# A change to a kernel

A Trainium2 kernel in Tile. Each change is traced through the code before it is run; then its result is given, and at the end why.

## The inputs

The reference program's inputs, by name, type and shape:

~~~text
x: float32 [8, 512, 256]
ctx_768: float32 [8, 64, 192]
mask_BxS2_bk0: bool [8, 64]
mask_BxS_bf1: bool [8, 512]
mask_BxS2_bf1: bool [8, 64]
L0_xattn_W_q: float32 [256, 512]
L0_xattn_W_k: float32 [192, 512]
L0_xattn_W_v: float32 [192, 512]
L0_xattn_W_o: float32 [512, 256]
L0_xattn_b_o: float32 [256]
L0_ffn_expert_sel: float32 [16, 256]
L0_ffn_keys: float32 [16, 256, 64]
L0_ffn_values: float32 [16, 64, 256]
L0_ffn_route_scale: float32 [1]
L1_xattn_Wq: float32 [256, 128]
L1_xattn_Wk: float32 [192, 128]
L1_xattn_Wv: float32 [192, 256]
L1_xattn_W_film_in: float32 [256, 512]
L1_xattn_b_film_in: float32 [512]
L1_xattn_W_film_out: float32 [256, 512]
L1_xattn_b_film_out: float32 [512]
L1_xattn_g_norm_in: float32 [256]
L1_xattn_b_norm_in: float32 [256]
L1_xattn_g_norm_out: float32 [256]
L1_xattn_b_norm_out: float32 [256]
L1_xattn_g_ffn: float32 [256]
L1_xattn_b_ffn: float32 [256]
L1_xattn_W1: float32 [256, 1024]
L1_xattn_b1: float32 [1024]
L1_xattn_W2: float32 [1024, 256]
L1_xattn_b2: float32 [256]
L1_xattn_log_dt: float32 [256]
L1_xattn_A_re: float32 [256, 64]
L1_xattn_A_im: float32 [256, 64]
L1_xattn_C_re: float32 [256, 64]
L1_xattn_C_im: float32 [256, 64]
L1_xattn_D_skip: float32 [256]
L1_xattn_mod_gate: float32 []
L1_ffn_gate_w: float32 [8, 256]
L1_ffn_ln_gamma: float32 [256]
L1_ffn_ln_beta: float32 [256]
L1_ffn_fc1s: float32 [8, 1024, 256]
L1_ffn_b1s: float32 [8, 1024]
L1_ffn_fc2s: float32 [8, 256, 1024]
L1_ffn_b2s: float32 [8, 256]
~~~

## The kernel

This version passes the check below. Parts that the changes do not touch are left out, as marked.

~~~python
import math
from types import SimpleNamespace
from contextlib import ExitStack
import concourse.bass as bass
import concourse.tile as tile
from concourse import mybir
from concourse._compat import with_exitstack
from concourse.masks import make_identity
F32 = mybir.dt.float32
I32 = mybir.dt.int32
U8 = mybir.dt.uint8
F16 = mybir.dt.float16
# ... lines 13 to 18 left out
P = 128
B, S, D = 8, 512, 256
NT = B * S
TPB = S // P
NTILE = NT // P
SC, DC = 64, 192
H0, H1 = 8, 4
NE0, NE1 = 16, 8
FF = 1024
NF = FF // P
NSTATE = 64
KTOP0 = 4
KTOP1 = 32
CAP = NT // NE1
NQ = CAP // P
ROW = D + NE1
# ... lines 35 to 41 stand in the diff
BUILD_STEPS = 175
ROUND = 12582912.0
INV2PI = 1.0 / (2.0 * math.pi)
PI_A = 6.28125
PI_B = 2.0 * math.pi - PI_A
SIN_MAX = 3.1415925
# ... lines 48 to 50 left out
def xattn_ffn_two_layers(ctx: ExitStack, tc: tile.TileContext, a: dict, out: bass.AP):
    nc = tc.nc
    def pool(stack, name, bufs=1, **kw):
        return stack.enter_context(tc.tile_pool(name=name, bufs=bufs, **kw))
    const = pool(ctx, "const")
    pt = [pool(ctx, "pt%d" % i, 1, space=PSUM) for i in range(2)]
    pm = [pool(ctx, "pm%d" % i, 2, space=PSUM) for i in range(2)]
    po = pool(ctx, "po", 2, space=PSUM)
    small = pool(ctx, "small", 4)
    dram = pool(ctx, "dram", 1, space=DRAM)
    turn = [0]
    def ps_t(i):
        return pt[i].tile([P, 512], F32, name="ps_t")
    def ps_m(i=None):
        if i is None:
            turn[0] += 1
            i = turn[0] % 2
        return pm[i].tile([P, 512], F32, name="ps_m")
    def ps_o():
        return po.tile([P, 512], F32, name="ps_o")
    def load(p, name, src, shape, dtype=F32, eng=None):
        t = p.tile(shape, dtype, name=name)
        (eng or nc.sync).dma_start(t, src)
        return t
    def spread_row(p, name, src, eng=None):
# ... lines 76 to 83 stand in the diff
    midr = mid_x.rearrange("(t p) d -> p t d", p=P)
    tab = dram.tile([NT, ROW], F32, name="tab")
    tabr = tab.rearrange("(t p) d -> p t d", p=P)
    ident = const.tile([P, P], F32, name="ident")
    make_identity(nc, ident)
    ident_h = const.tile([P, P], BF16, name="ident_h")
    nc.vector.tensor_copy(ident_h, ident)
# ... lines 91 to 93 left out
    scores = const.tile([P, NTILE, NE1], F32, name="scores")
    def key_bias(p, src, name):
        m8 = p.tile([P, B * SC], U8, name=name + "_u8")
        nc.scalar.dma_start(m8, src.partition_broadcast(P))
        mb = p.tile([P, B * SC], F32, name=name)
        nc.vector.tensor_scalar(mb, m8, 1.0, FMAX, ALU.subtract, ALU.mult)
        return mb
    def inv_sqrt(dst, var):
        nc.gpsimd.tensor_scalar(dst, var, EPS, None, ALU.add)
        nc.gpsimd.tensor_tensor(dst, dst, bcast(mhalf, dst.shape), ALU.pow)
    class Norm:
        def __init__(self, name, twice=False, scale_only=False):
            self.mv = const.tile([P, NTILE, 2], F32, name="mv_" + name)
            self.rs = const.tile([P, NTILE], F32, name="rs_" + name)
            self.nm = None if scale_only else const.tile([P, NTILE], F32, name="nm_" + name)
            self.r2 = const.tile([P, NTILE], F32, name="r2_" + name) if twice else None
        def rows(self, src, t):
# ... lines 111 to 120 stand in the diff
            if self.r2 is not None:
                r2 = self.r2[:, sl]
                nc.gpsimd.tensor_tensor(r2, self.rs[:, sl], self.rs[:, sl], ALU.mult)
                nc.gpsimd.tensor_tensor(r2, r2, self.mv[:, sl, 1], ALU.mult)
                inv_sqrt(r2, r2)
        def apply(self, dst, src, t):
            nc.scalar.activation(
                dst, src, AF.Identity, bias=self.nm[:, t : t + 1], scale=self.rs[:, t : t + 1]
            )
# ... lines 130 to 146 stand in the diff
            nc.tensor.matmul(ps, lhsT, rhs, start=(i == 0), stop=(i == n - 1))
    center = [const.tile([P, P], F32, name="center%d" % i) for i in range(2)]
    nc.vector.tensor_scalar(center[0], ident, 1.0 / D, None, ALU.subtract)
    nc.gpsimd.memset(center[1], -1.0 / D)
    def centered(w, n):
        for c in range(0, n, 512):
            cols = slice(c, min(c + 512, n))
            pss = []
            for m in range(2):
                ps = ps_m()[:, : cols.stop - c]
                mm(ps, [(center[(k + m) % 2], w[:, k, cols]) for k in range(2)])
                pss.append(ps)
            for m in range(2):
                nc.vector.tensor_copy(w[:, m, cols], pss[m])
    def emit(parts):
        due = []
        for i, (g, n, t0, t1) in enumerate(parts):
            due += [(t0 + (t1 - t0) * (k + 0.5) / n, i) for k in range(n)]
        for _, i in sorted(due):
# ... lines 166 to 177 stand in the diff
                    rhs[:, f, :],
                    start=(f == 0 and j % 2 == 0),
                    stop=(f == NF - 1 and j % 2 == 1),
                )
            yield
        return [v.rearrange("p (i d) -> p i d", i=2) for v in acc]
    eb = pool(ctx, "early_b")
    kblk = eb.tile([P, B, H1, SC], F32, name="kblk")
    nc.gpsimd.memset(kblk, 0.0)
    V1T = eb.tile([P, 2, B * SC], F32, name="V1T")
    sr, sl = ExitStack(), ExitStack()
    fw = pool(sr, "f0_c", side="right")
    xa = pool(sr, "xa", 3, side="right")
    f0t = pool(sr, "f0_t", 2, side="right")
    xs = {}
    xt = pool(sl, "xt", 2)
    xts = {}
    xTr = a["xT"].rearrange("(k p) t -> p k t", p=P)
    def load_x(b):
        xs[b] = xa.tile([P, TPB, D], F32, name="xa")
        nc.sync.dma_start(xs[b], xr[:, tiles(b), :])
    def load_xT(b):
        xts[b] = xt.tile([P, 2, S], F32, name="xT")
        nc.sync.dma_start(xts[b], xTr[:, :, b * S : (b + 1) * S])
    cw = pool(sl, "a0_c")
    M0 = cw.tile([P, 2, B, H0, SC], F32, name="M0")
    VO = cw.tile([P, B, H0 // 2, D], F32, name="VO")
    with ExitStack() as s0:
        wp = pool(s0, "a0_w")
        ctxT = load(wp, "ctxT", a["ctxT"].rearrange("(c p) s -> p c s", c=2), [96, 2, B * SC], eng=nc.scalar)
        wk = load(wp, "wk", a["Wk0"].rearrange("(c p) n -> p c n", c=2), [96, 2, 512], eng=nc.scalar)
        wqT = load(wp, "wqT", a["WqT0"].rearrange("(c p) n -> p c n", p=P), [P, 4, D], eng=nc.scalar)
        wv = load(wp, "wv", a["Wv0"].rearrange("(c p) n -> p c n", c=2), [96, 2, 512])
        wo = load(wp, "wo", a["Wo0"].rearrange("(c p) n -> p c n", p=P), [P, 4, D])
# ... lines 212 to 217 left out
        wk1 = load(wp, "wk1", a["Wk1"].rearrange("(c p) n -> p c n", c=2), [96, 2, P])
        wv1 = load(wp, "wv1", a["Wv1"].rearrange("(c p) n -> p c n", c=2), [96, 2, D])
        keys = load(fw, "keys", a["keys"].rearrange("(k p) n -> p k n", p=P), [P, 2, FF])
        vals = load(fw, "vals", a["vals"].rearrange("(c p) n -> p c n", p=P), [P, NF, D])
        selT = load(fw, "selT", a["selT"].rearrange("(k p) n -> p k n", p=P), [P, 2, NE0])
# ... lines 223 to 232 left out
        for w, dst in ((wk, kT), (wv, vT)):
# ... lines 234 to 254 left out
        ps = ps_m()
# ... lines 256 to 268 left out
        nc.gpsimd.iota(sp_i, [[1, NE0], [0, 64]], base=3 * NE0, channel_multiplier=-1)
        nc.vector.tensor_scalar(sp_i, sp_i, NE0 - 1, None, ALU.bitwise_and)
        nc.vector.tensor_scalar(spread.rearrange("p f n -> p (f n)"), sp_i, 0.0, None, ALU.is_equal)
    def conv_kernel(stack):
        kg = pool(stack, "kg")
        shp = [P, D]
# ... lines 275 to 287 left out
        def ts(o, i0, s1, s2, op0, op1=ALU.bypass, eng=nc.vector):
# ... lines 289 to 384 left out
        def u_part(c):
            n = 64
            d0 = c * n
            shape = [P, n, 16]
# ... lines 389 to 400 left out
            yield from reduced(kts[0].tile(shape, F32, name="k_k"), w)
# ... lines 402 to 416 left out
        def v_part(c):
            n = 32
            d0 = c * n
            shape = [P, n, 32]
# ... lines 421 to 433 left out
            yield from reduced(kts[0].tile(shape, F32, name="k_k"), w)
# ... lines 435 to 442 left out
            src = ps[0:32, :].rearrange("p (d a q) -> p q a d", d=32, q=4)
            for q in range(4):
                nc.vector.tensor_copy(Kt[q * 32 : (q + 1) * 32, :, d0 : d0 + n], src[:, q, :, :])
        def transform():
            FW = []
            for j, name in enumerate(("k_e", "k_w", "k_c", "k_k")):
                FW.append(kts[0].tile([P, 1024], F32, name=name))
# ... lines 450 to 467 left out
    def attend0(b):
        xb, xT = xs[b], xts.pop(b)
# ... lines 470 to 474 left out
        def weights(j):
            ps = ps_m(0)
            mm(
                ps,
                [
                    (xT[:, k, j * P : (j + 1) * P], M0[:, k, b, :, :].rearrange("p h j -> p (h j)"))
# ... lines 481 to 483 left out
            sc = a0t.tile([P, H0, SC], F32, name="sc", bufs=4)
            nc.vector.scalar_tensor_tensor(
                sc,
                ps.rearrange("p (h j) -> p h j", h=H0),
                n_a0.rs[:, b * TPB + j : b * TPB + j + 1],
                bcast(mb0[:, b * SC : (b + 1) * SC].unsqueeze(1), [P, H0, SC]),
# ... lines 490 to 492 left out
            mx = small.tile([P, H0], F32, name="mx0")
            nc.vector.tensor_reduce(mx, sc, AX.X, ALU.max)
            nc.vector.tensor_tensor(sc, sc, bcast(mx.unsqueeze(2), [P, H0, SC]), ALU.subtract)
            nc.scalar.activation(sc, sc, AF.Exp)
            sm = small.tile([P, H0], F32, name="sm0")
            nc.vector.tensor_reduce(sm, sc, AX.X, ALU.add)
            nc.vector.reciprocal(sm, sm)
            nc.gpsimd.tensor_tensor(sc, sc, bcast(sm.unsqueeze(2), [P, H0, SC]), ALU.mult)
            return sc
        def values(j, sc):
            pe = ps_t(0)
            scf = sc.rearrange("p h j -> p (h j)")
            for q in range(4):
                nc.tensor.transpose(pe[:, q * P : (q + 1) * P], scf[:, q * P : (q + 1) * P], ident)
            eT = a0t.tile([P, 4, P], F32, name="eT")
            nc.scalar.copy(eT.rearrange("p q t -> p (q t)"), pe)
            ps = ps_m(0)
            mm(ps[:, :D], [(eT[:, q, :], VO[:, b, q, :]) for q in range(4)])
            nc.vector.tensor_tensor(xb[:, j, :], ps[:, :D], xb[:, j, :], ALU.add)
            n_f0.rows(xb[:, j, :], b * TPB + j)
        scs = {}
        for j in range(TPB + 2):
            if j < TPB:
                scs[j] = weights(j)
                yield
            if j > 1:
                values(j - 2, scs.pop(j - 2))
                yield
        n_f0.close(b)
# ... lines 522 to 528 stand in the diff
            mm(
                psr[:, j * NE0 : (j + 1) * NE0],
                [(xT[:, k, j * P : (j + 1) * P], selT[:, k, :]) for k in range(2)],
            )
        NP = NE0 + 8 - KTOP0
        lg = f0t.tile([P, TPB, NP], F32, name="lg")
        nc.gpsimd.memset(lg[:, :, NE0:NP], PAD)
        rs = n_f0.rs[:, tiles(b)]
        nc.vector.tensor_tensor(
            lg[:, :, 0:NE0],
            psr[:, : TPB * NE0].rearrange("p (j e) -> p j e", j=TPB),
            bcast(rs.unsqueeze(2), [P, TPB, NE0]),
            ALU.mult,
        )
        w = f0t.tile([P, TPB, NE0], F32, name="w")
        nc.scalar.activation(w, lg[:, :, 0:NE0], AF.Sigmoid)
        m8 = f0t.tile([P, TPB, 8], F32, name="m8")
        wrk = f0t.tile([P, TPB, NP], F32, name="wrk")
        for j in range(TPB):
            nc.vector.max(m8[:, j, :], lg[:, j, :])
        nc.vector.memset(m8[:, :, KTOP0:8], PAD)
        for j in range(TPB):
            nc.vector.match_replace(wrk[:, j, :], m8[:, j, :], lg[:, j, :], 2.0 * PAD)
        sel = f0t.tile([P, TPB, NE0], F32, name="sel")
        nc.vector.tensor_tensor(sel, wrk[:, :, 0:NE0], lg[:, :, 0:NE0], ALU.not_equal)
        nc.vector.tensor_tensor(w, w, sel, ALU.mult)
        sm = small.tile([P, TPB], F32, name="sm1")
# ... lines 556 to 558 left out
        nc.vector.scalar_tensor_tensor(sm, sm, rsc, rs, ALU.mult, ALU.mult)
        nc.vector.tensor_tensor(w, w, bcast(sm.unsqueeze(2), [P, TPB, NE0]), ALU.mult)
        w3 = f0t.tile([P, TPB, 3, NE0], BF16, name="w3")
        for i in range(3):
            nc.vector.tensor_copy(w3[:, :, i, :], w)
            if i < 2:
                nc.vector.tensor_tensor(w, w, w3[:, :, i, :], ALU.subtract)
        yield
        pw = pt[1].tile([P, 1024], BF16, name="ps_t")
# ... lines 568 to 571 left out
        wT = f0t.tile([3 * NE0, S], BF16, name="wT")
        nc.scalar.copy(wT, pw[: 3 * NE0, :S])
        routed[b] = xT, wT
    def experts0(b):
        xb = xs[b]
        xT, wT = routed.pop(b)
        def first(f):
            ps = ps_m(1)
            mm(ps, [(keys[:, k, f * P : (f + 1) * P], xT[:, k, :]) for k in range(2)])
            wB = ps_m(1)
            mm(wB, [(spread[:, f, :], wT)])
            h = f0t.tile([P, S], F32, name="hT", bufs=3)
# ... lines 584 to 586 left out
        for i, acc in enumerate((yield from two_layers(first, vals))):
            pair = xb[:, 2 * i : 2 * i + 2, :]
            nc.vector.tensor_tensor(pair, acc, pair, ALU.add)
            for j in (2 * i, 2 * i + 1):
                n_a1.rows(xb[:, j, :], b * TPB + j)
        n_a1.close(b)
        nc.sync.dma_start(midr[:, tiles(b), :], xb)
    build = conv_kernel(sl)
    def staged(b):
        load_x(b)
        yield
    def staged_T(b):
# ... lines 599 to 609 stand in the diff
        nc.vector.tensor_scalar(ns.wq1, ns.wq1, 1.0 / math.sqrt(32.0), None, ALU.mult)
        gate = ns.gate = spread_row(a1c, "gate", a["mod_gate"])
        ns.mb1 = key_bias(a1c, a["mask2"], "mb1")
        tm8 = load(a1c, "tm8", a["tmask"], [P, NTILE], U8)
        ns.tm = a1c.tile([P, NTILE], F32, name="tm")
        nc.vector.tensor_scalar(ns.tm, tm8, 1.0 / H1, None, ALU.mult)
        with ExitStack() as st:
# ... lines 617 to 622 left out
        ns.FX = load(a1c, "FX", a["FX"].rearrange("(j p) k -> p j k", p=P), [P, 2, 1024])
        ns.a1t = pool(s2l, "a1_t", 2)
        ns.cvt = pool(s2l, "cv_t", 2)
    def dense():
        sr.close()
        late = pool(s2r, "late", side="right")
        ns.IW = load(late, "IW", a["IW"].rearrange("(f p) t -> p f t", p=P), [P, 8, 2 * P])
        ns.w1 = load(late, "w1", a["W1"].rearrange("(k p) n -> p k n", p=P), [P, 2, FF])
        ns.w2 = load(late, "w2", a["W2"].rearrange("(c p) n -> p c n", p=P), [P, NF, D])
        ns.gff = load(late, "gff", a["g_ffn"], [P, 2])
        ns.bff = load(late, "bff", a["b_ffn"], [P, 2])
        ns.b1 = load(late, "b1", a["b1"], [P, NF])
        ns.b2 = spread_row(late, "b2", a["b2"])
        ns.gout = spread_row(late, "gout", a["g_out"])
        ns.bout = spread_row(late, "bout", a["b_out"])
        ns.gwT = load(late, "gwT", a["gwT"].rearrange("(k p) n -> p k n", p=P), [P, 2, NE1])
        centered(ns.gwT, NE1)
        ns.f1t = pool(s2r, "f1_t", 2, side="right")
        ns.zt_p = pool(s2r, "z_t", side="right")
    def film_weights(tmp, wname, bname, name, gb=None):
        w = load(ns.a1c, name + "_w", a[wname].rearrange("(k p) n -> p k n", p=P), [P, 2, 2 * D])
# ... lines 644 to 648 left out
        if gb is not None:
            for rows, v in ((slice(0, P), w), (slice(64, 65), brow[64:65].unsqueeze(1))):
                n = rows.stop - rows.start
                s, h = v[:, :, :D], v[:, :, D:]
                g, b_ = (bcast(t[rows].unsqueeze(1), [n, v.shape[1], D]) for t in gb)
                t = tmp.tile([P, 2, D], F32, name=name + "_t")[rows, : v.shape[1]]
# ... lines 655 to 658 left out
    def film(which, b):
        w, brow = ns.films[which]
        ps = ps_m(0)
        mm(ps[0:SC, :], [(V1T[:, k, b * SC : (b + 1) * SC], w[:, k, :]) for k in range(2)])
        F = ns.a1t.tile([65, 2 * D], F32, name="F" + which, bufs=1)
        nc.scalar.copy(F[0:SC, :], ps[0:SC, :])
        nc.gpsimd.tensor_copy(F[64:65, :], brow[64:65, :])
        return F
    xbs, xis, ams = {}, {}, {}
    def attend1(b):
# ... lines 669 to 675 stand in the diff
        nc.scalar.copy(qT, psq)
        yield
        am = ns.a1t.tile([P, TPB, SC], F32, name="am")
        scs = []
        for j in range(TPB):
            ps = ps_m(0)
            mm(
# ... lines 683 to 685 left out
            sc = ns.a1t.tile([P, H1, SC], F32, name="sc1", bufs=5)
            nc.vector.scalar_tensor_tensor(
                sc,
                ps[:, : H1 * SC].rearrange("p (h j) -> p h j", h=H1),
                n_a1.rs[:, b * TPB + j : b * TPB + j + 1],
                bcast(ns.mb1[:, b * SC : (b + 1) * SC].unsqueeze(1), [P, H1, SC]),
# ... lines 692 to 694 left out
            scs.append(sc)
        yield
        for j in range(TPB):
            t = b * TPB + j
            sc = scs[j]
            wrk = ns.a1t.tile([P, H1, SC], F32, name="wrk1", bufs=3)
            top = ns.a1t.tile([P, H1, KTOP1], F32, name="top", bufs=3)
            sm = small.tile([P, H1], F32, name="sm2")
            nmx = small.tile([P, H1], F32, name="nmx")
            for i in range(0, KTOP1, 8):
                for h in range(H1):
                    m8 = top[:, h, i : i + 8]
                    src = sc if i == 0 else wrk
                    nc.vector.max(m8, src[:, h, :])
                    nc.vector.match_replace(wrk[:, h, :], m8, src[:, h, :], -FMAX)
# ... lines 710 to 712 left out
            nc.vector.tensor_tensor(wrk, wrk, sc, ALU.not_equal)
            for h in range(H1):
                nc.scalar.activation(
                    top[:, h, :], top[:, h, :], AF.Exp, bias=nmx[:, h : h + 1], accum_out=sm[:, h : h + 1]
                )
                nc.scalar.activation(sc[:, h, :], sc[:, h, :], AF.Exp, bias=nmx[:, h : h + 1])
# ... lines 719 to 731 left out
        for j in range(TPB):
            t = b * TPB + j
            ps = ps_m(0)
            mm(ps, [(amT[:, j * P : (j + 1) * P], Fin)])
            v = xi[:, j, :]
            n_a1.apply(v, xb[:, j, :], t)
# ... lines 738 to 741 left out
    def convolve(b):
        xb, xi, amT = xbs[b], xis[b], ams.pop(b)
        Fout = film("out", b)
        fold = [ns.cvt.tile([P, 2, D], F32, name="fold%d" % i, bufs=1) for i in range(2)]
        nc.vector.tensor_tensor(fold[0], xi[:, 0:2, :], xi[:, 2:4, :], ALU.add)
        nc.gpsimd.tensor_tensor(fold[1], xi[:, 0:2, :], xi[:, 2:4, :], ALU.subtract)
        yield
        yf = [None] * 8
        for f in range(4):
            ps = ps_m(0)
            for c in range(2):
                mm(
# ... lines 754 to 760 left out
            for o, (kk, op) in enumerate(((Kf8, ALU.subtract), (KfX, ALU.add))):
                t = ns.cvt.tile([P, 2, D], F32, name="t%d" % o)
                nc.vector.tensor_tensor(t, xf, kk[:, f], ALU.mult)
                y = ns.cvt.tile([P, D], F32, name="yf", bufs=10)
# ... lines 765 to 767 left out
        for h in range(2):
            ps = ps_m(0)
            for i, part in enumerate(((0, 1, 6, 7), (4, 5, 2, 3))):
                mm(ps[:, i * D : (i + 1) * D], [(ns.IW[:, f, h * P : (h + 1) * P], yf[f]) for f in part])
            yield
            even = ns.cvt.tile([P, D], F32, name="even")
            nc.scalar.copy(even, ps[:, :D])
            for j, op in ((h, ALU.add), (h + 2, ALU.subtract)):
                t = b * TPB + j
                yv = ns.cvt.tile([P, D], F32, name="yv")
# ... lines 778 to 783 stand in the diff
                nc.vector.tensor_tensor(yv, yv, psf[:, D:], ALU.add)
# ... lines 785 to 866 stand in the diff
        parts += [
            (attend0(b), 10, b, b + 1),
            (route0(b), 3, b + 1.05, b + 1.35),
            (experts0(b), 17, b + 1.5, b + 2.4),
        ]
        if b >= 3:
            parts.append((staged(b), 1, b - 0.5, b - 0.5))
        if b >= 2:
            parts.append((staged_T(b), 1, b - 0.6, b - 0.6))
# ... lines 876 to 1027 stand in the diff
        for q in range(NQ):
            y = yp.tile([P, ROW], F32, name="y")
            nc.gpsimd.indirect_dma_start(
                out=y,
                out_offset=None,
                in_=tab[:, :],
                in_offset=bass.IndirectOffsetOnAxis(ap=idx[:, q : q + 1], axis=0),
            )
            ys.append(y)
# ... lines 1037 to 1060 stand in the diff
                out_offset=bass.IndirectOffsetOnAxis(ap=idx[:, q : q + 1], axis=0),
                in_=o,
                in_offset=None,
# ... lines 1064 to 1070 stand in the diff
    return np.concatenate([p, P + p, S - 1 - p, S - P - 1 - p])
def _dft():
    import numpy as np
    n = 2 * S
    t = np.arange(S, dtype=np.float64)[:, None]
    k = np.concatenate([np.arange(0, S, 2), np.arange(1, S, 2)])
    ki = k.copy()
    ki[0] = S
# ... lines 1079 to 1081 left out
    fw[:, S] = np.where(np.arange(S) % 2 == 0, 1.0, -1.0)
    h = 2.0 * np.arange(S // 2, dtype=np.float64)[:, None] + 1.0
# ... lines 1084 to 1086 left out
    w = np.full(2 * S, 2.0 / n)
    w[0] = w[S] = 1.0 / n
    iw = fx.T * w[:, None]
    return [np.ascontiguousarray(v.astype(np.float32)) for v in (fw, fx, iw)]
def _layout(i):
# ... lines 1092 to 1101 left out
    return {
        "x": c(i["x"][:, place, :].reshape(NT, D)),
        "xT": c(i["x"][:, place, :].reshape(NT, D).T),
        "ctxT": c(i["ctx_768"].reshape(B * SC, DC).T),
# ... lines 1106 to 1169 left out
~~~

## The check

Each version is built for the chip and then run in the instruction-level simulator with its race detector on. The run must end, and the outputs must be finite and agree with the reference within bounds. A version can fail by a data race, a semaphore race, a deadlock, NaN or inf, wrong values, a read of memory that it has not written, or a refusal by the build. The simulator fills memory that was never written with NaN and refuses most reads of bytes that still belong to an earlier tile. Tile gives a tile its slot at its first write; tiles of one tag take their slots in the order in which the code first writes them, while other ready work may be reordered; a deadlock over slots is found when the kernel is built. The race detector takes semaphore waits and drains, with what follows from them, as order. Queue order serves between TensorE's matmuls and transposes, except in the row-tile case below; on another engine it does not order a compute instruction's write after an earlier compute instruction's read, whatever the distance. It also counts as data races, when nothing orders them, two engines on one PSUM bank and 32-partition quadrant, reads included; two matmuls from different row tiles of one tiling mode into one bank and quadrant; and two Pool instructions in which different Q7 cores both read or both write the same 16 partitions, the cores being counted from each operand's start partition. A wait on an engine's compute instruction covers its earlier compute instructions. Most reads of SBUF or PSUM bytes last written under another tensor's name are refused, padding included.

## Change 1, to the kernel above

~~~diff
--- before.py
+++ after.py
@@ -35,7 +35,7 @@
 EPS = 1e-5
 FMAX = 3.4028234663852886e38
 PAD = -1e30
-OUT_OF_LIST = 1024.0
+LISTED = 8192
 TOK_SHIFT = 2048.0
 IN_TIME = (0, 1, 3, 2)
 SEARCH_ROUNDS = 13
@@ -76,8 +76,13 @@
         return load(p, name, src.partition_broadcast(P), [P, src.shape[0]], F32, eng)
     def bcast(ap, shape):
         return ap.to_broadcast(shape)
-    def tiles(b):
-        return slice(b * TPB, (b + 1) * TPB)
+    def of_half(h):
+        return slice(0, TPB) if h is None else slice(h, TPB, 2)
+    def js_of(h):
+        return range(TPB)[of_half(h)]
+    def tiles(b, h=None):
+        s = of_half(h)
+        return slice(b * TPB + s.start, b * TPB + s.stop, s.step)
     xr = a["x"].rearrange("(t p) d -> p t d", p=P)
     outr = out.rearrange("(t p) d -> p t d", p=P)
     mid_x = dram.tile([NT, D], F32, name="mid_x")
@@ -111,10 +116,10 @@
             st = small.tile([P, 6], F32, name="bnst")
             nc.vector.bn_stats(st, src)
             nc.vector.bn_aggr(self.mv[:, t, :], st)
-        def close(self, b):
-            sl = tiles(b)
+        def close(self, b, h=None, shift=True):
+            sl = tiles(b, h)
             inv_sqrt(self.rs[:, sl], self.mv[:, sl, 1])
-            if self.nm is not None:
+            if self.nm is not None and shift:
                 nc.vector.scalar_tensor_tensor(
                     self.nm[:, sl], self.mv[:, sl, 0], -1.0, self.rs[:, sl], ALU.mult, ALU.mult
                 )
@@ -130,17 +135,16 @@
     n_a0, n_f0 = Norm("a0", scale_only=True), Norm("f0", scale_only=True)
     n_f1, n_out = Norm("f1"), Norm("out")
     n_a1, n_z = Norm("a1", True), Norm("z", True)
-    def transposed(i, p, rows, name, evict=None, **kw):
-        dst = p.tile([P, D // P, S], F32, name=name, **kw)
+    def transposed(i, dst, rows, evict=None):
+        n = len(rows) * P
         for k in range(D // P):
             ps = ps_t((i + k) % 2 if i > 1 else i)
             for j, r in enumerate(rows):
                 nc.tensor.transpose(ps[:, j * P : (j + 1) * P], r[:, k * P : (k + 1) * P], ident)
             if evict is None:
-                nc.scalar.copy(dst[:, k, :], ps)
+                nc.scalar.copy(dst[:, k, :], ps[:, :n])
             else:
-                evict(dst[:, k, :], ps, k)
-        return dst
+                evict(dst[:, k, :], ps[:, :n], k)
     def mm(ps, pairs):
         n = len(pairs)
         for i, (lhsT, rhs) in enumerate(pairs):
@@ -166,12 +170,12 @@
             next(parts[i][0], None)
         for p in parts:
             assert next(p[0], "done") == "done", p
-    def two_layers(first, rhs):
-        acc = [ps_o() for _ in range(TPB // 2)]
+    def two_layers(first, rhs, n=TPB):
+        acc = [ps_o() for _ in range(n // 2)]
         for f in range(NF):
             h = first(f)
             yield
-            for j in range(TPB):
+            for j in range(n):
                 nc.tensor.matmul(
                     acc[j // 2][:, (j % 2) * D : (j % 2 + 1) * D],
                     h[:, j * P : (j + 1) * P],
@@ -522,7 +526,8 @@
     routed = {}
     def route0(b):
         xb = xs[b]
-        xT = transposed(1, f0t, [xb[:, j, :] for j in range(TPB)], "xT0")
+        xT = f0t.tile([P, 2, S], F32, name="xT0")
+        transposed(1, xT, [xb[:, j, :] for j in range(TPB)])
         yield
         psr = ps_m(1)
         for j in range(TPB):
@@ -599,11 +604,11 @@
         load_xT(b)
         yield
     ns = SimpleNamespace()
-    s2l, s2r, sx = ExitStack(), ExitStack(), ExitStack()
+    s2l, s2r = ExitStack(), ExitStack()
     def convolving():
         sl.close()
-        ns.xb_p = pool(sx, "xb", 4)
-        ns.xi_p = pool(sx, "xi", 4)
+        ns.xb_p = pool(ctx, "xb", 4)
+        ns.xi_p = pool(ctx, "xi", 4)
         a1c = ns.a1c = pool(s2l, "a1_c")
         ns.wq1 = load(a1c, "wq1", a["Wq1"].rearrange("(k p) n -> p k n", p=P), [P, 2, P])
         centered(ns.wq1, P)
@@ -669,7 +674,8 @@
         xb = xbs[b] = ns.xb_p.tile([P, TPB, D], F32, name="xb")
         nc.sync.dma_start(xb, midr[:, tiles(b), :])
         xi = xis[b] = ns.xi_p.tile([P, TPB, D], F32, name="xi")
-        uT = transposed(0, ns.a1t, [xb[:, j, :] for j in range(TPB)], "uT", bufs=1)
+        uT = ns.a1t.tile([P, 2, S], F32, name="uT", bufs=1)
+        transposed(0, uT, [xb[:, j, :] for j in range(TPB)])
         psq = ps_m(0)
         mm(psq, [(ns.wq1[:, k, :], uT[:, k, :]) for k in range(2)])
         qT = ns.a1t.tile([P, S], F32, name="qT")
@@ -778,6 +784,7 @@
                 nc.vector.tensor_tensor(yv, even, ps[:, D:], op)
                 u = ns.cvt.tile([P, D], F32, name="u")
                 n_a1.apply(u, xb[:, j, :], t)
+                nc.gpsimd.tensor_tensor(xb[:, j, :], xb[:, j, :], ns.bout, ALU.add)
                 psf = ps_m(0)
                 mm(psf, [(amT[:, j * P : (j + 1) * P], Fout)])
                 nc.vector.tensor_tensor(yv, yv, psf[:, :D], ALU.mult)
@@ -785,82 +792,168 @@
                 nc.gpsimd.tensor_tensor(xi[:, j, :], yv, u, ALU.add)
                 n_f1.rows(xi[:, j, :], t)
                 yield
-        n_f1.close(b)
-    def dense1(b):
-        xi = xis[b]
+            if b == B - 1:
+                n_f1.close(b, h)
+        if b < B - 1:
+            n_f1.close(b)
+    def dense1(b, h=None):
+        xi, js = xis[b], js_of(h)
+        n = len(js)
         hn = ns.f1t.tile([P, TPB, D], F32, name="hn", bufs=1)
-        for j in range(TPB):
-            n_f1.apply(hn[:, j, :], xi[:, j, :], b * TPB + j)
+        for i, j in enumerate(js):
+            n_f1.apply(hn[:, i, :], xi[:, j, :], b * TPB + j)
             nc.gpsimd.tensor_tensor(xi[:, j, :], xi[:, j, :], ns.b2, ALU.add)
         def affine(dst, src, k):
             nc.scalar.activation(dst, src, AF.Identity, bias=ns.bff[:, k : k + 1], scale=ns.gff[:, k : k + 1])
-        hT = transposed(1, ns.f1t, [hn[:, j, :] for j in range(TPB)], "hT1", affine)
+        hT = ns.f1t.tile([P, 2, S], F32, name="hT1")[:, :, : n * P]
+        transposed(1, hT, [hn[:, i, :] for i in range(n)], affine)
         yield
         def first(f):
-            ps = ps_m(1)
+            ps = ps_m(1)[:, : n * P]
             mm(ps, [(ns.w1[:, k, f * P : (f + 1) * P], hT[:, k, :]) for k in range(2)])
-            g = ns.f1t.tile([P, S], F32, name="gT", bufs=4)
+            g = ns.f1t.tile([P, S], F32, name="gT", bufs=4)[:, : n * P]
             nc.scalar.activation(g, ps, AF.Gelu, bias=ns.b1[:, f : f + 1])
             return g
-        for i, acc in enumerate((yield from two_layers(first, ns.w2))):
-            pair = xi[:, 2 * i : 2 * i + 2, :]
-            nc.vector.tensor_tensor(pair, acc, pair, ALU.add)
-            for j in (2 * i, 2 * i + 1):
+        for i, acc in enumerate((yield from two_layers(first, ns.w2, n))):
+            pair = js[2 * i : 2 * i + 2]
+            rows = xi[:, pair[0] : pair[-1] + 1 : pair.step, :]
+            nc.vector.tensor_tensor(rows, acc, rows, ALU.add)
+            for j in pair:
                 n_out.rows(xi[:, j, :], b * TPB + j)
-        n_out.close(b)
-    def settle(b):
-        xb, xi = xbs[b], xis[b]
-        for j in range(TPB):
+        n_out.close(b, h, shift=h is None)
+    zs = {}
+    def settle(b, h=None):
+        xb, xi, js = xbs[b], xis[b], js_of(h)
+        if b not in zs:
+            zs[b] = ns.zt_p.tile([P, TPB, D], F32, name="z")
+        for j in js:
             t = b * TPB + j
             r = ns.zt_p.tile([P, D], F32, name="r_out", bufs=2)
-            n_out.apply(r, xi[:, j, :], t)
-            nc.gpsimd.tensor_tensor(r, r, ns.gout, ALU.mult)
-            nc.gpsimd.tensor_tensor(r, r, ns.bout, ALU.add)
-            nc.vector.tensor_tensor(xb[:, j, :], xb[:, j, :], r, ALU.add)
+            if h is None:
+                n_out.apply(r, xi[:, j, :], t)
+                nc.gpsimd.tensor_tensor(r, r, ns.gout, ALU.mult)
+                nc.vector.tensor_tensor(xb[:, j, :], xb[:, j, :], r, ALU.add)
+            else:
+                nc.vector.scalar_tensor_tensor(
+                    r, xi[:, j, :], n_out.mv[:, t, 0:1], ns.gout, ALU.subtract, ALU.mult
+                )
+                nc.vector.scalar_tensor_tensor(
+                    xb[:, j, :], r, n_out.rs[:, t : t + 1], xb[:, j, :], ALU.mult, ALU.add
+                )
             n_z.rows(xb[:, j, :], t)
             yield
-        n_z.close(b)
-        z = zs[b] = ns.zt_p.tile([P, TPB, D], F32, name="z")
-        for j in range(TPB):
-            n_z.apply(z[:, j, :], xb[:, j, :], b * TPB + j)
-    zs = {}
-    def offer(b):
-        xis.pop(b)
-        xb, z = xbs.pop(b), zs.pop(b)
-        zT = transposed(1, ns.zt_p, [xb[:, j, :] for j in range(TPB)], "zT")
+        n_z.close(b, h)
+        for j in js:
+            n_z.apply(zs[b][:, j, :], xb[:, j, :], b * TPB + j)
+    zTs, zts = {}, {}
+    def offer(b, h=None):
+        xb, z, js = xbs[b], zs[b], js_of(h)
+        if b not in zTs:
+            zTs[b] = ns.zt_p.tile([P, TPB // 2, 2, 2 * P], F32, name="zT")
+            zts[b] = ns.zt_p.tile([P, TPB, ROW], F32, name="zt")
+        for g in range(2) if h is None else [h]:
+            transposed(1, zTs[b][:, g], [xb[:, j, :] for j in js_of(g)])
         yield
-        for j in range(TPB):
+        for j in js:
             nc.gpsimd.tensor_tensor(xb[:, j, :], xb[:, j, :], z[:, j, :], ALU.add)
-        zt = ns.zt_p.tile([P, TPB, ROW], F32, name="zt")
-        for j in range(TPB):
+        zt = zts[b]
+        ps = ps_m(1)
+        for j in js:
+            mm(
+                ps[:, j * NE1 : (j + 1) * NE1],
+                [(zTs[b][:, j % 2, k, j // 2 * P : (j // 2 + 1) * P], ns.gwT[:, k, :]) for k in range(2)],
+            )
+        lg = small.tile([P, TPB, NE1], F32, name="lg1")
+        part = of_half(h)
+        nc.vector.tensor_tensor(
+            lg[:, part],
+            ps[:, : TPB * NE1].rearrange("p (j e) -> p j e", j=TPB)[:, part],
+            bcast(n_z.rs[:, tiles(b, h)].unsqueeze(2), [P, len(js), NE1]),
+            ALU.mult,
+        )
+        nc.scalar.activation(lg[:, part], lg[:, part], AF.Tanh)
+        sc = scores[:, b * TPB : (b + 1) * TPB, :]
+        for i, j, n, di in {None: ((0, 0, 2, 1), (2, 3, 1, 1), (3, 2, 1, 1)), 0: ((0, 0, 2, 3),), 1: ((1, 1, 2, 1),)}[h]:
+            dj = 1 if h is None else 2
+            to, fr = slice(i, i + (n - 1) * di + 1, di), slice(j, j + (n - 1) * dj + 1, dj)
+            nc.vector.tensor_scalar(sc[:, to, :], lg[:, fr, :], 1.0, 0.5, ALU.add, ALU.mult)
+            nc.gpsimd.tensor_copy(zt[:, fr, D:], sc[:, to, :])
+        for j in js:
             t = b * TPB + j
             nc.scalar.activation(zt[:, j, :D], z[:, j, :], AF.Identity, scale=n_z.r2[:, t : t + 1])
-        ps = ps_m(1)
-        for j in range(TPB):
-            mm(
-                ps[:, j * NE1 : (j + 1) * NE1],
-                [(zT[:, k, j * P : (j + 1) * P], ns.gwT[:, k, :]) for k in range(2)],
-            )
-        sl = tiles(b)
-        lg = small.tile([P, TPB, NE1], F32, name="lg1")
-        nc.vector.tensor_tensor(
-            lg,
-            ps[:, : TPB * NE1].rearrange("p (j e) -> p j e", j=TPB),
-            bcast(n_z.rs[:, sl].unsqueeze(2), [P, TPB, NE1]),
-            ALU.mult,
-        )
-        for i, j in ((0, 0), (2, 3), (3, 2)):
-            n = 2 if i == 0 else 1
-            nc.scalar.activation(scores[:, b * TPB + i : b * TPB + i + n, :], lg[:, j : j + n, :], AF.Tanh)
-        nc.vector.tensor_scalar(scores[:, sl, :], scores[:, sl, :], 1.0, 0.5, ALU.add, ALU.mult)
-        nc.sync.dma_start(outr[:, sl, :], xb)
-        nc.gpsimd.tensor_copy(zt[:, 0:2, D:], scores[:, b * TPB : b * TPB + 2, :])
-        for i, j in enumerate(IN_TIME[2:]):
-            nc.gpsimd.tensor_copy(zt[:, j, D:], scores[:, b * TPB + 2 + i, :])
-        nc.sync.dma_start(tabr[:, sl, :], zt)
+        sl = tiles(b, h)
+        nc.sync.dma_start(outr[:, sl, :], xb[:, part])
+        nc.sync.dma_start(tabr[:, sl, :], zt[:, part])
     def once(action):
         action()
         yield
+    def fc_weights(e):
+        f1 = ns.wpool.tile([P, 2, FF], F32, name="fc1")
+        nc.sync.dma_start(f1, a["fc1T"][e].rearrange("(k p) n -> p k n", p=P))
+        f2 = ns.wpool.tile([P, NF, D], F32, name="fc2")
+        nc.sync.dma_start(f2, a["fc2T"][e].rearrange("(c p) n -> p c n", p=P))
+        return f1, f2
+    def transposed_scores(h):
+        pst = ps_t(0)
+        nc.tensor.transpose(
+            pst[:, :P], scores.rearrange("p t e -> p (t e)")[:, h * P : (h + 1) * P], ident
+        )
+        nc.vector.tensor_copy(ns.sT[:, h * P : (h + 1) * P], pst[:, :P])
+    def constants(p):
+        def iota(name, shape, dtype, pattern, base=0, mul=0):
+            t = p.tile(shape, dtype, name=name)
+            nc.gpsimd.iota(
+                t, pattern, base=base, channel_multiplier=mul, allow_small_or_imprecise_dtypes=True
+            )
+            return t
+        ns.iota_s = iota("iota_s", [P, P, NTILE], F16, [[1, P], [0, NTILE]])
+        ns.qi = iota("qi", [P, NQ], F32, [[1, NQ]], base=LISTED // P)
+        ns.tok = p.tile([P, NTILE], F32, name="tok")
+        tok4 = ns.tok.rearrange("p (b i) -> p b i", i=TPB)
+        for i, j in enumerate(IN_TIME):
+            nc.gpsimd.iota(
+                tok4[:, :, i],
+                [[S, B]],
+                base=j * P - int(TOK_SHIFT),
+                channel_multiplier=1,
+                allow_small_or_imprecise_dtypes=True,
+            )
+        ns.ones_h = p.tile([P, P], F16, name="ones_h")
+        nc.gpsimd.memset(ns.ones_h, 1.0)
+        ns.behind = []
+        for i, sign in enumerate((1, -1)):
+            t = p.tile([P, P], F16, name="behind%d" % i)
+            nc.gpsimd.memset(t, -1.0)
+            nc.gpsimd.affine_select(
+                out=t, in_=t, compare_op=ALU.is_gt, fill=0.0, base=0,
+                pattern=[[-sign, P]], channel_multiplier=sign,
+            )
+            nc.vector.scalar_tensor_tensor(t, ident, float(LISTED), t, ALU.mult, ALU.add)
+            ns.behind.append(t)
+        same_i = iota("same_i", [P, P], I32, [[1, P]], base=P, mul=-1)
+        nc.vector.tensor_scalar(same_i, same_i, NE1 - 1, None, ALU.bitwise_and)
+        ns.same = p.tile([P, P], F32, name="same")
+        nc.vector.tensor_scalar(ns.same, same_i, 0.0, None, ALU.is_equal)
+        third = iota("third", [P, 3], F32, [[1, 3]], base=1)
+        ns.step = p.tile([P, SEARCH_ROUNDS, 3], F32, name="step")
+        for r in range(SEARCH_ROUNDS):
+            nc.vector.tensor_scalar(ns.step[:, r, :], third, 2.0 ** (-1 - 2 * r), None, ALU.mult)
+        ns.seg = p.tile([P, NE1, 2 * NTILE], F32, name="seg")
+        nc.gpsimd.memset(ns.seg, 1.0)
+        nc.gpsimd.memset(ns.seg[:, :, 0:1], 0.0)
+    def ending():
+        s2l.close()
+        last = ns.last = pool(ctx, "last")
+        ns.gam = load(last, "gam", a["gamma"], [P, 2])
+        ns.bet = load(last, "bet", a["beta"], [P, 2])
+        ns.bb1 = load(last, "bb1", a["b1s"], [P, NE1 * NF])
+        ns.bb2 = last.tile([P, NE1, D], F32, name="bb2")
+        nc.sync.dma_start(ns.bb2.rearrange("p e d -> p (e d)"), a["b2s"].partition_broadcast(P))
+        ns.wpool = pool(ctx, "fc_w", 2)
+        ns.fcs = {e: fc_weights(e) for e in range(2)}
+        constants(last)
+        ns.sT = last.tile([P, 2 * P], F32, name="sT")
+        transposed_scores(0)
     T2 = 8.0
     parts = [(build, BUILD_STEPS, 0.8, 7.4)]
     for b in range(B):
@@ -876,152 +969,103 @@
     parts += [(once(convolving), 1, T2, T2), (once(dense), 1, B + 1.45, B + 1.45)]
     for b in range(B):
         t = T2 + b
-        parts += [
-            (attend1(b), 20, t + 0.05, t + 1),
-            (convolve(b), 12, t + 1.2, t + 2.2),
-            (dense1(b), 18, t + 2.25, t + 3.25),
-            (settle(b), 5, t + 3.3, t + 3.45),
-            (offer(b), 2, t + 3.7, t + 3.9),
-        ]
-    parts.append((once(s2l.close), 1, T2 + B + 1.25, T2 + B + 1.25))
+        parts += [(attend1(b), 20, t + 0.05, t + 1), (convolve(b), 12, t + 1.2, t + 2.2)]
+        if b < B - 1:
+            parts += [
+                (dense1(b), 18, t + 2.25, t + 3.25),
+                (settle(b), 5, t + 3.3, t + 3.45),
+                (offer(b), 2, t + 3.7, t + 3.9),
+            ]
+        else:
+            for h in range(2):
+                u = t + 2.0 + 0.5 * h
+                parts += [
+                    (dense1(b, h), 18, u, u + 0.55),
+                    (settle(b, h), 3, u + 0.6, u + 0.65),
+                    (offer(b, h), 2, u + 0.75, u + 0.8),
+                ]
+    parts.append((once(ending), 1, T2 + B + 1.3, T2 + B + 1.3))
     emit(parts)
     s2r.close()
-    sx.close()
-    last = pool(ctx, "last")
-    gam = load(last, "gam", a["gamma"], [P, 2])
-    bet = load(last, "bet", a["beta"], [P, 2])
-    bb1 = load(last, "bb1", a["b1s"], [P, NE1 * NF])
-    bb2 = last.tile([P, NE1, D], F32, name="bb2")
-    nc.sync.dma_start(bb2.rearrange("p e d -> p (e d)"), a["b2s"].partition_broadcast(P))
-    iota_a = last.tile([P, P], F16, name="iota_a")
-    nc.gpsimd.iota(iota_a, [[1, P]], base=0, channel_multiplier=0, allow_small_or_imprecise_dtypes=True)
-    tok = last.tile([P, NTILE], F32, name="tok")
-    tok4 = tok.rearrange("p (b i) -> p b i", i=TPB)
-    for i, j in enumerate(IN_TIME):
-        nc.gpsimd.iota(
-            tok4[:, :, i],
-            [[S, B]],
-            base=j * P - int(TOK_SHIFT),
-            channel_multiplier=1,
-            allow_small_or_imprecise_dtypes=True,
-        )
-    ones_h = last.tile([P, P], F16, name="ones_h")
-    nc.gpsimd.memset(ones_h, 1.0)
-    behind = last.tile([P, P], F16, name="behind")
-    nc.gpsimd.memset(behind, -1.0)
-    nc.gpsimd.affine_select(
-        out=behind, in_=behind, compare_op=ALU.is_ge, fill=0.0, base=0, pattern=[[-1, P]], channel_multiplier=1
-    )
-    behind_m = last.tile([P, P], F16, name="behind_m")
-    nc.gpsimd.memset(behind_m, -1.0)
-    nc.gpsimd.affine_select(
-        out=behind_m, in_=behind_m, compare_op=ALU.is_ge, fill=0.0, base=0, pattern=[[1, P]], channel_multiplier=-1
-    )
-    same_i = last.tile([P, P], I32, name="same_i")
-    nc.gpsimd.iota(same_i, [[1, P]], base=P, channel_multiplier=-1)
-    nc.vector.tensor_scalar(same_i, same_i, NE1 - 1, None, ALU.bitwise_and)
-    same = last.tile([P, P], F16, name="same")
-    nc.vector.tensor_scalar(same, same_i, 0.0, None, ALU.is_equal)
-    third = last.tile([P, 3], F32, name="third")
-    nc.gpsimd.iota(third, [[1, 3]], base=1, channel_multiplier=0, allow_small_or_imprecise_dtypes=True)
-    step = last.tile([P, SEARCH_ROUNDS, 3], F32, name="step")
-    for r in range(SEARCH_ROUNDS):
-        nc.vector.tensor_scalar(step[:, r, :], third, 2.0 ** (-1 - 2 * r), None, ALU.mult)
-    wpool = pool(ctx, "fc_w", 2)
-    def fc_weights(e):
-        f1 = wpool.tile([P, 2, FF], F32, name="fc1")
-        nc.sync.dma_start(f1, a["fc1T"][e].rearrange("(k p) n -> p k n", p=P))
-        f2 = wpool.tile([P, NF, D], F32, name="fc2")
-        nc.sync.dma_start(f2, a["fc2T"][e].rearrange("(c p) n -> p c n", p=P))
-        return f1, f2
-    fcs = {e: fc_weights(e) for e in range(2)}
-    scores_f = scores.rearrange("p t e -> p (t e)")
-    sT = last.tile([P, 2 * P], F32, name="sT")
-    pst = ps_t(0)
-    for h in range(2):
-        nc.tensor.transpose(pst[:, h * P : (h + 1) * P], scores_f[:, h * P : (h + 1) * P], ident)
-    nc.vector.tensor_copy(sT, pst[:, : 2 * P])
+    transposed_scores(1)
+    sT, last = ns.sT, ns.last
     thr = last.tile([P, 1], F32, name="thr")
     nc.vector.memset(thr, 0.0)
     for r in range(SEARCH_ROUNDS):
-        cand = small.tile([P, 3], F32, name="cand")
-        nc.vector.tensor_scalar(cand, step[:, r, :], thr, None, ALU.add)
         cnt = small.tile([P, 3], F32, name="cnt")
         for i in range(3):
             ge = small.tile([P, 2 * P], F16, name="ge")
-            nc.vector.tensor_scalar(
-                ge, sT, cand[:, i : i + 1], None, ALU.is_ge, ALU.add, accum_out=cnt[:, i : i + 1]
-            )
-        cnt_h = small.tile([P, 3], F16, name="cnt_h")
-        nc.vector.tensor_copy(cnt_h, cnt)
+            nc.vector.scalar_tensor_tensor(
+                ge,
+                sT,
+                thr,
+                bcast(ns.step[:, r, i : i + 1], [P, 2 * P]),
+                ALU.subtract,
+                ALU.is_ge,
+                accum_out=cnt[:, i : i + 1],
+            )
         pso = ps_o()
-        mm(pso[:, :3], [(same, cnt_h)])
+        mm(pso[:, :3], [(ns.same, cnt)])
         ok = small.tile([P, 3], F32, name="ok")
         taken = small.tile([P, 1], F32, name="taken")
         nc.vector.tensor_scalar(ok, pso[:, :3], CAP - 0.5, None, ALU.is_ge, ALU.add, accum_out=taken)
         nc.vector.scalar_tensor_tensor(thr, taken, 2.0 ** (-1 - 2 * r), thr, ALU.mult, ALU.add)
-    thr_w = last.tile([P, P], F32, name="thr_w")
-    nc.vector.tensor_copy(thr_w, bcast(thr, [P, P]))
     pst = ps_t(1)
-    nc.tensor.transpose(pst[:, :P], thr_w, ident)
-    by_e = scores.rearrange("p t e -> p e t")
+    nc.tensor.transpose(pst[:, :P], bcast(thr, [P, P]), ident)
     shp = [P, NE1, NTILE]
     slot = last.tile(shp, F16, name="slot")
-    tokq = last.tile([P, NE1, NTILE, NQ], F16, name="tokq")
+    part = last.tile([P, 2, NE1, NTILE], I32, name="part")
     with ExitStack() as s7:
         sp = pool(s7, "sel_p")
-        cat = sp.tile([P, 2, NE1, NTILE], F16, name="cat")
-        tb = sp.tile([P, NE1], F32, name="tb")
-        nc.vector.tensor_copy(tb, pst[:, :NE1])
-        tbb = bcast(tb.unsqueeze(2), shp)
-        nc.vector.tensor_tensor(cat[:, 0], by_e, tbb, ALU.is_gt)
-        nc.vector.tensor_tensor(cat[:, 1], by_e, tbb, ALU.is_equal)
-        catf = cat.rearrange("p g e t -> p (g e t)")
+        cat = sp.tile([P, NE1, 2, NTILE], F16, name="cat")
+        by_e = scores.rearrange("p t e -> p e t")
+        tbb = bcast(pst[:, :NE1].unsqueeze(2), shp)
+        nc.vector.tensor_tensor(cat[:, :, 0, :], by_e, tbb, ALU.is_gt)
+        nc.vector.tensor_tensor(cat[:, :, 1, :], by_e, tbb, ALU.is_equal)
+        catf = cat.rearrange("p e g t -> p (e g t)")
         total = ps_m()
-        mm(total, [(ones_h, catf)])
+        mm(total, [(ns.ones_h, catf)])
         within = ps_m()
         cat4 = catf.rearrange("p (n i) -> p n i", i=TPB)
         within4 = within.rearrange("p (n i) -> p n i", i=TPB)
-        mm(within4[:, :, 0:2], [(behind, cat4[:, :, 0:2])])
-        mm(within4[:, :, 2:4], [(behind_m, cat4[:, :, 2:4])])
-        seg = sp.tile([P, 2 * NE1, NTILE], F32, name="seg")
-        nc.gpsimd.memset(seg, 1.0)
-        nc.gpsimd.memset(seg[:, :, 0:1], 0.0)
-        run = sp.tile([P, 2, NE1, NTILE], F32, name="run")
-        runf = run.rearrange("p g e t -> p (g e t)")
+        mm(within4[:, :, 0:2], [(ns.behind[0], cat4[:, :, 0:2])])
+        mm(within4[:, :, 2:4], [(ns.behind[1], cat4[:, :, 2:4])])
+        run = sp.tile([P, NE1, 2, NTILE], F32, name="run")
+        runf = run.rearrange("p e g t -> p (e g t)")
         nc.vector.tensor_tensor_scan(
-            runf, seg.rearrange("p g t -> p (g t)"), total, 0.0, ALU.mult, ALU.add
+            runf, ns.seg.rearrange("p e t -> p (e t)"), total, 0.0, ALU.mult, ALU.add
         )
-        pos2 = sp.tile([P, 2, NE1, NTILE], F32, name="pos2")
-        pos2f = pos2.rearrange("p g e t -> p (g e t)")
-        nc.vector.tensor_tensor(pos2f, runf, within, ALU.add)
-        nc.vector.tensor_tensor(
-            pos2[:, 1], pos2[:, 1], bcast(run[:, 0, :, NTILE - 1 : NTILE], shp), ALU.add
-        )
-        nc.vector.scalar_tensor_tensor(pos2f, pos2f, OUT_OF_LIST, catf, ALU.subtract, ALU.mult)
+        nc.vector.scalar_tensor_tensor(runf, runf, -1.0, within, ALU.add, ALU.add)
         pos = sp.tile(shp, I32, name="pos")
-        nc.vector.scalar_tensor_tensor(pos, pos2[:, 0], OUT_OF_LIST, pos2[:, 1], ALU.add, ALU.add)
-        part = sp.tile([P, 2, NE1, NTILE], I32, name="part")
+        nc.vector.tensor_tensor(pos, run[:, :, 0, :], run[:, :, 1, :], ALU.max)
+        nc.vector.tensor_scalar(part[:, 1], pos, 7, None, ALU.logical_shift_right)
         nc.vector.tensor_scalar(part[:, 0], pos, P - 1, None, ALU.bitwise_and)
-        nc.vector.tensor_scalar(part[:, 1], pos, 7, None, ALU.logical_shift_right)
         nc.vector.tensor_copy(slot, part[:, 0])
-        tkb = bcast(tok.unsqueeze(1), shp)
-        for q in range(NQ):
-            nc.vector.scalar_tensor_tensor(
-                tokq[:, :, :, q], part[:, 1], float(q), tkb, ALU.is_equal, ALU.mult
-            )
     wk2 = pool(ctx, "x_t", 2)
     yp = pool(ctx, "x_y", 3 * NQ)
     def listed(e):
-        hot = wk2.tile([P, NTILE, P], F16, name="hot")
+        hot = wk2.tile([P, P, NTILE], F16, name="hot")
+        shape = [P, NTILE, NQ]
+        tokq = wk2.tile(shape, F16, name="tokq")
         nc.vector.tensor_tensor(
-            hot,
-            bcast(iota_a.unsqueeze(1), [P, NTILE, P]),
-            bcast(slot[:, e, :].unsqueeze(2), [P, NTILE, P]),
-            ALU.is_equal,
+            tokq, bcast(part[:, 1, e, :].unsqueeze(2), shape), bcast(ns.qi.unsqueeze(1), shape), ALU.is_equal
         )
+        nc.vector.tensor_tensor(tokq, tokq, bcast(ns.tok.unsqueeze(2), shape), ALU.mult)
         pso = ps_o()
-        mm(pso[:, :NQ], [(hot[:, t, :], tokq[:, e, t, :]) for t in range(NTILE)])
+        n = NTILE // 2
+        for g in range(2):
+            ts = slice(g * n, (g + 1) * n)
+            ins = nc.vector.tensor_tensor(
+                hot[:, :, ts],
+                ns.iota_s[:, :, ts],
+                bcast(slot[:, e, ts].unsqueeze(1), [P, P, n]),
+                ALU.is_equal,
+            )
+            tc.keep_in_program_order(ins)
+            for t in range(g * n, (g + 1) * n):
+                nc.tensor.matmul(
+                    pso[:, :NQ], hot[:, :, t], tokq[:, t, :], start=(t == 0), stop=(t == NTILE - 1)
+                )
         idx = wk2.tile([P, NQ], I32, name="idx", bufs=3)
         nc.vector.tensor_scalar(idx, pso[:, :NQ], TOK_SHIFT, None, ALU.add)
         ys = []
@@ -1037,24 +1081,27 @@
         return idx, ys
     lists = {0: listed(0)}
     for e in range(NE1):
-        f1, f2 = fcs.pop(e)
+        f1, f2 = ns.fcs.pop(e)
         if e + 1 < NE1:
             lists[e + 1] = listed(e + 1)
         idx, ys = lists.pop(e)
         def affine(dst, src, k):
-            nc.scalar.activation(dst, src, AF.Identity, bias=bet[:, k : k + 1], scale=gam[:, k : k + 1])
-        yT = transposed(2, wk2, ys, "yT", affine)
+            nc.scalar.activation(
+                dst, src, AF.Identity, bias=ns.bet[:, k : k + 1], scale=ns.gam[:, k : k + 1]
+            )
+        yT = wk2.tile([P, 2, CAP], F32, name="yT")
+        transposed(2, yT, ys, affine)
         gT = wk2.tile([P, NF, CAP], F32, name="gT2")
         for f in range(NF):
             ps = ps_m()
             mm(ps, [(f1[:, k, f * P : (f + 1) * P], yT[:, k, :]) for k in range(2)])
             c = e * NF + f
-            nc.scalar.activation(gT[:, f, :], ps, AF.Gelu_apprx_tanh, bias=bb1[:, c : c + 1])
+            nc.scalar.activation(gT[:, f, :], ps, AF.Gelu_apprx_tanh, bias=ns.bb1[:, c : c + 1])
         for q in range(NQ):
             pso = ps_o()
             mm(pso[:, :D], [(gT[:, f, q * P : (q + 1) * P], f2[:, f, :]) for f in range(NF)])
             o = wk2.tile([P, D], F32, name="o", bufs=2 * NQ)
-            nc.vector.tensor_tensor(o, pso[:, :D], bb2[:, e, :], ALU.add)
+            nc.vector.tensor_tensor(o, pso[:, :D], ns.bb2[:, e, :], ALU.add)
             nc.vector.tensor_scalar(o, o, ys[q][:, D + e : D + e + 1], None, ALU.mult)
             nc.gpsimd.indirect_dma_start(
                 out=out,
@@ -1064,7 +1111,7 @@
                 compute_op=ALU.add,
             )
         if e + 2 < NE1:
-            fcs[e + 2] = fc_weights(e + 2)
+            ns.fcs[e + 2] = fc_weights(e + 2)
 def _places():
     import numpy as np
     p = np.arange(P)
~~~

### Trace

1. The hunks, in order.
   - Constants: `OUT_OF_LIST` goes, `LISTED = 8192` comes.
   - `tiles(b, h)`, `of_half`, `js_of`: stride-2 halves of four row tiles.
   - `Norm.close`: half slices and a `shift` switch.
   - `transposed`: takes a destination and evicts `ps[:, :n]`.
   - `two_layers`: `n // 2` accumulators from `po`.
   - `route0` and `attend1`: allocate their own transposed tiles.
   - `convolving`: xb and xi pools move to `ctx`.
   - `convolve`: adds `ns.bout` into xb; closes `n_f1` by half for b = 7.
   - `dense1`, `settle`, `offer`: half versions; tags hn, hT1, gT, z, zT, zt, lg1.
   - `ending` and `constants`: the pools `last` and `fc_w` and the constants, now inside `emit`.
   - Schedule: b = 7 splits into halves at u = t + 2.0 + 0.5h.
   - Search and selection: fp32 counts, max of two runs, new slot coding; `listed` builds in two groups; renames to `ns`.

2. Halves. `js_of(0)` = 0, 2 and `js_of(1)` = 1, 3. `tiles(7, 0)` = slice(28, 32, 2) and `tiles(7, 1)` = slice(29, 32, 2), which is 29, 31. `convolve` handles `j` in `(h, h + 2)`, the same pairs. With 1 + 4 + 6 yields against 12 steps, `n_f1.close(7, 0)` comes in step 9, at 16.2 + 8.5/12 = 16.91. `dense1(7, 0)` starts at 17.0 + 0.55·0.5/18 = 17.015, so the statistics are traced first.

3. Is `ns.bout` loaded before `convolve(0)` adds it? `dense` is emitted at B + 1.45 = 9.45. The first add is in step 7, at 9.2 + 6.5/12 = 9.74. The load comes first. `settle` no longer adds `ns.bout`, so it enters once. The add follows `n_a1.apply(u, xb[:, j, :], t)`, and all its operands are in SBUF, which GpSimd may use.

4. Half `settle`: `(xi - mean)·gout`, then `·rs + xb`. This equals the full form, and nm is not needed, matching `shift=h is None`.

5. Score mapping in `offer`. For h = 0 the tuple (0, 0, 2, 3) gives `to` = 0, 3 and `fr` = 0, 2. `IN_TIME = (0, 1, 3, 2)` puts j = 2 in slot 3. For h = 1, `to` = 1, 2 and `fr` = 1, 3, and slot 2 holds j = 3. Both agree. Only written columns of `ps` and `lg` are read, through `part`.

6. Does the overlap of `dense1(6)` and `dense1(7, 0)` starve `po`? `dense1(6)` (16.25 to 17.25) holds both `po` slots until its step 18 at 17.222. `dense1(7, 0)` first writes its accumulator in step 3, at 17.076, so that write must wait for 6. The gT order around there is f6(6) at 17.000, f0(7) at 17.046, f1(7) at 17.107, f7(6) at 17.111. Four slots carry those four, and f6(6), f7(6) are consumed by matmuls into accumulators already held. `dense1(6)` can finish, so this wait resolves through reordering of ready work.

7. The tags in `z_t` come next. The pool is `ns.zt_p = pool(s2r, "z_t", side="right")`, and `pool` defaults to `bufs=1`. z, zT and zt therefore have one slot each. The times that `emit` computes are:
   - `settle(6)`: 5 steps in 17.3 to 17.45; z(6) is written in the last, at 17.435.
   - `settle(7, 0)`: u = 15 + 2.0 = 17.0, 3 steps in 17.6 to 17.65; z(7) is first written at 17.642.
   - `offer(6)`: 2 steps in 17.7 to 17.9, at 17.75 and 17.85.
   - `offer(7, 0)`: 2 steps in 17.75 to 17.8, at 17.7625 and 17.7875.
   - `offer(7, 1)`: from 18.25.

   Both steps of `offer(7, 0)` thus fall between the two steps of `offer(6)`.

8. Which zt is first written earlier? The first step of `offer` ends at the `yield` after the transposes. The first write of zt is `nc.gpsimd.tensor_copy(zt[:, fr, D:], sc[:, to, :])`, in the second step. For b = 7 that is at 17.7875; for b = 6 it is at 17.85. The tile() call gives no slot, and tiles of one tag are first written in code order, so zt(7) takes the only zt slot before zt(6).

9. Can zt(7) be released before zt(6) is needed? zt(7) serves both halves through `zts[b]`. Its accessors include `nc.scalar.activation(zt[:, j, :D], z[:, j, :], ...)` for b = 7 and the two `tabr` DMAs, the last in `offer(7, 1)`. The activation needs z(7).

10. Can z(7) be written? The z slot goes in order 6, then 7. z(7) needs z(6) released, after all of its readers. Those readers are in the second step of `offer(6)`: the add `xb + z`, and the activation `zt[:, j, :D]` from `z[:, j, :]` with b = 6. That activation writes zt(6), which needs the zt slot.

11. The cycle is closed: zt(6) waits for the release of zt(7); zt(7) waits for its activation from z(7); z(7) waits for the release of z(6); z(6) waits for the activation that writes zt(6). Could reordering break it? Reordering lets `offer(6)` matmuls, tanh and add run early, but its reader of z(6) is itself the instruction that needs zt(6). No other slot exists in either tag. Before the change `offer(b)` ended at t + 3.9 and the next `settle` began at t + 4.3, so these orders never crossed.

12. zT alone: zT(6) is first written at 17.75 and zT(7) at 17.7625; the readers of zT(6) are matmuls that need no zt, so zT(7) follows. This tag adds no cycle of its own.

13. `ending` at 17.3 follows `convolve(7)`, whose last step is at 17.158, so `s2l.close()` is late enough. `transposed_scores(0)` reads scores of tiles 0 to 15, written by `offer(3)` before 14.9; the other half is transposed after `emit`.

14. Selection, briefly. A chosen token gets a position below 4096 from one run, while a diagonal of 8192 in `behind` raises a listed entry, matched by `qi` with base 64 (8192/128). `tc.keep_in_program_order` has no printed definition, so no finding rests on it.

15. Weighing: the cycle in step 11 does not depend on timing in the machine, only on the emission order and single slots, so it holds on every schedule and precedes any value. The forecast is a deadlock over slots, to be found while the kernel is built.

Verdict before the run: it deadlocks (chance of passing: 5 in 100).

### Result

The version deadlocked.

~~~text
DeadlockException: Deadlock detected!
Tile fc1_9206 (needed by I-9207, InstDMACopy from kernel.py::892) is waiting for a slot of tag 'fc1' (without tag= or offset=, a tile's tag is its name) of pool 'fc_w' (bufs=2); all of that tag's slots are held by fc1_8433, fc1_8437.
Tile fc2_9208 (needed by I-9209, InstDMACopy from kernel.py::894) is waiting for a slot of tag 'fc2' (without tag= or offset=, a tile's tag is its name) of pool 'fc_w' (bufs=2); all of that tag's slots are held by fc2_8435, fc2_8439.
Tile z_8587 (needed by I-8609, InstActivation from kernel.py::132) is waiting for a slot of tag 'z' (without tag= or offset=, a tile's tag is its name) of pool 'z_t' (bufs=1); all of that tag's slots are held by z_8488.
Tile ps_t_8649 (needed by I-8650, InstMatmult from kernel.py::143) is waiting for a slot of tag 'ps_t' (without tag= or offset=, a tile's tag is its name) of pool 'pt1' (bufs=1); all of that tag's slots are held by ps_t_8645.
Tile zT_8643 (needed by I-8648, InstTensorCopy from kernel.py::145) is waiting for a slot of tag 'zT' (without tag= or offset=, a tile's tag is its name) of pool 'z_t' (bufs=1); all of that tag's slots are held by zT_8623.
If the tiles on a line above must be live at the same time, raise bufs= for their tag or give some of them another tag.
  line 1210, in kernel: with tile.TileContext(nc, schedule_with_timeline_sim=True) as tc:
~~~

## Trying a fix

Step 11 found it: z_8587 is z(7), kept out by z_8488, z(6). The zT line corrects step 12: `ps_m(1)` order puts the matmuls reading zT_8623 behind those needing zT_8643. `offer(6)` must finish before `settle(7, 0)` and `offer(7, 0)` write; moving `offer(b)` restores that.

~~~diff
--- before.py
+++ after.py
@@ -975,5 +975,5 @@
                 (dense1(b), 18, t + 2.25, t + 3.25),
                 (settle(b), 5, t + 3.3, t + 3.45),
-                (offer(b), 2, t + 3.7, t + 3.9),
+                (offer(b), 2, t + 3.5, t + 3.6),
             ]
         else:
~~~

The steps of `offer(6)` now fall at 17.525 and 17.575, after `settle(6)` at 17.435 and before z(7) at 17.642 and zT(7) at 17.7625. All z, zT, zt and logit tiles then follow batch order. No pool grows. `offer(6)` now interleaves with `dense1(7, 1)` on `ps_t` and `ps_m(1)`, whose evictions need nothing later. The chief risk is a race or wrong value in the halves or the selection, hidden until now. Chance of passing: 77 in 100.

The patched version passed the check.

The run confirms that with both steps of `offer(6)` traced before those of `offer(7, 0)` the build ends and the check passes; the patched version was not run on a chip. It cures the fault and keeps the halves, though every full-block `offer(b)` moves and only b = 6 crossed. "`offer(6)` must finish before `settle(7, 0)`" is not shown: starting `offer(7, 0)` after 17.85 is another, untested, place.

## Why change 1 failed

The check's rule decides it: tiles of one tag are first written in the order in which the code writes them, so an earlier tile blocks by its place even while it holds no slot. `emit` sets that order by time. Before the change each batch's `offer` came wholly before the next batch's, so the `zt` tiles and the gate tiles that `offer` takes from `ps_m(1)` kept batch order. The `ps_m(1)` link is likely; no line of the message names it.

On a chip. The build stops while the instructions are being ordered, so no program exists and nothing reaches a chip.

The trace in hindsight. Steps 7, 8 and 10 decided it: `offer(7, 0)` lies inside `offer(6)`, and the message confirms the z pair. Step 12 is false in "This tag adds no cycle of its own": the message lists zT as waiting, and the gate matmuls of 6 come behind those of 7 in `ps_m(1)`. Step 11 errs likewise with "lets `offer(6)` matmuls, tanh and add run early": by that order matmuls and tanh cannot, only the add can. Step 8's "zt(7) takes the only zt slot" is false: its first write comes after gate matmuls that need zT(7), never written; it blocks by order. Step 2's four yields rest partly on left-out lines. No `po` or gT line appears, in keeping with step 6. The patched version passes with the other hunks unchanged, which is in keeping with steps 2 to 5, 13 and 14.

To carry over. When a schedule lets one block's generator run between two steps of another's, list each shared tag, PSUM included, in emission order, and check whether the earlier tile's last reader needs a tile emitted after the later block's tile of the same tag. That deadlocks where the later block's tile waits for the earlier tile's slot before it can be written or, where slots are short, released.
